# A change to a kernel

A Trainium2 kernel in raw Bass. Each change is traced through the code before it is run; then its result is given, and at the end why.

## The inputs

From the reference program:

~~~python
kernel_name = 'mk_early_fusion_embed_d1_tok_img256_r4_a2ace6'
~~~

The reference program's inputs, by name, type and shape:

~~~text
x: float32 [8, 64, 64, 64]
x_txt: int32 [8, 128]
L0_tok_Wq: float32 [64, 64]
L0_tok_bq: float32 [64]
L0_tok_Wk: float32 [64, 64]
L0_tok_bk: float32 [64]
L0_tok_Wv: float32 [64, 64]
L0_tok_bv: float32 [64]
L0_tok_Wo: float32 [64, 64]
L0_tok_bo: float32 [64]
L0_txt_shared_embedding: float32 [12504, 64]
L0_txt_hash_weights_table: float32 [25000, 2]
L0_attn_Wf: float32 [64, 512]
L0_attn_Uf: float32 [128, 512]
L0_attn_bf: float32 [512]
L0_attn_Wb: float32 [64, 512]
L0_attn_Ub: float32 [128, 512]
L0_attn_bb: float32 [512]
L0_attn_Wd: float32 [256, 512]
L0_attn_Ud: float32 [128, 512]
L0_attn_bd: float32 [512]
L0_attn_Wo: float32 [128, 64]
L0_attn_bo: float32 [64]
L0_ffn_attention_mask: float32 [8, 1, 1, 1024]
L0_ffn_wr: float32 [64, 1]
L0_ffn_br: float32 [1]
L0_ffn_w1: float32 [64, 256]
L0_ffn_b1: float32 [256]
L0_ffn_w2: float32 [256, 64]
L0_ffn_b2: float32 [64]
~~~

## The kernel

This version passes the check below. Parts that the changes do not touch are left out, as marked.

~~~python
from contextlib import ExitStack
import concourse.bass as bass
from concourse import mybir
F32 = mybir.dt.float32
F16 = mybir.dt.float16
BF16 = mybir.dt.bfloat16
I32 = mybir.dt.int32
ALU = mybir.AluOpType
ACT = mybir.ActivationFunctionType
AX = mybir.AxisListType
B, D, W = 8, 64, 64
GS, NH = 8, 8
T_IMG, T_TXT = (W // GS) ** 2, 128
# ... lines 14 to 16 left out
STRIPS = W // GS
SC = GS * B
TOK = T * B
CH_T = 16
CC = CH_T * B
CHUNKS = T // CH_T
TXT_CHUNKS = T_TXT // CH_T
IMG_CHUNKS = T_IMG // CH_T
HALF = T // 2
KEEP = max(1, int(0.5 * T)) - 1
EPS = 1e-5
# ... lines 28 to 32 left out
H_SCALE = 2.0 ** 15
U_SCALE = 2.0 ** 4
X_SCALE = 2.0 ** 12
W_SCALE = H_SCALE * U_SCALE / X_SCALE
SEED_SCALE = 2.0 ** 5
SEED_IDENT = H_SCALE * U_SCALE / SEED_SCALE
Z_ACT = 0.5 / (H_SCALE * U_SCALE)
NEG = -30000.0
ROOT_MAGIC = float(0x5f3759df)
GELU_C, GELU_S = 0.044715, 0.7978845608028654
PA = {}
_at = 0
for _name, _n in (("ident", 128), ("wq", 128), ("wk", 128), ("headmask", 16), ("bq", 1), ("res0", D), ("res1", D),
                  ("Uf", 512), ("Ub", 512), ("Wx2", 1024),
                  ("Ud", 512), ("Wd0", 512), ("Wd1", 512), ("bd", 4), ("Wo", D), ("w2a", 128), ("w2b", 128), ("b2", 1),
                  ("before", HALF)):
# ... lines 49 to 55 stand in the diff
    PB[_name] = (_at, _at + _n)
    _at += _n
PB_N = _at
# ... lines 59 to 63 left out
PC_N = _at
BUFS = 4
EARLY = 2
BLOCKS = PAIRS * 4
def build(nc, xg, xt, ids, table, hashw, packa, packb, packc, biasx, maskc, out):
    with ExitStack() as ctx:
        def sb(name, shape, dt=F32):
            return ctx.enter_context(nc.sbuf_tensor(name, shape, dt))
        def psum(name):
            return ctx.enter_context(nc.psum_tensor(name, [128, 512], F32))
        def sem(name):
            return ctx.enter_context(nc.semaphore(name))
        ca = sb("ca", [128, PA_N])
        cb = sb("cb", [65, PB_N])
        cc = sb("cc", [D, PC_N])
        bw = sb("bw", [128, 2 * 512])
        mk = sb("mk", [2, 640], F16)
        def A(name, rows=128):
            return ca[0:rows, PA[name][0]:PA[name][1]]
        def Bc(name, rows=D):
            return cb[0:rows, PB[name][0]:PB[name][1]]
        def Cc(name):
            return cc[:, PC[name][0]:PC[name][1]]
        X = sb("X", [128, BUFS, BLOCKS * 128])
# ... lines 88 to 91 left out
        qm = sb("qm", [128, 512])
        qk = sb("qk", [128, 512])
# ... lines 94 to 110 left out
        hidx = sb("hidx", [128, 2 * B], I32)
        widx = sb("widx", [128, B], I32)
        emb = sb("emb", [128, 2, TXT_CHUNKS, D])
        hwt = sb("hwt", [128, TXT_CHUNKS, 2])
        txt = sb("txt", [128, TXT_CHUNKS, D])
        sqT = sb("sqT", [D, T_IMG * B])
        spread = sb("spread", [128, T_IMG * B])
        xs = sb("xs", [128, T_IMG * B])
# ... lines 119 to 129 stand in the diff
        WC = sb("WC", [128, 2 * 512], F16)
        ident16 = sb("ident16", [128, 128], F16)
        Ua = sb("Ua", [128, 3 * 512], F16)
        Ul = sb("Ul", [128, 3 * 512], F16)
        Wda = sb("Wda", [128, 2 * 512], F16)
        Wdl = sb("Wdl", [128, 2 * 512], F16)
        G = [sb(f"G{d}", [128, 2, 5, B]) for d in range(2)]
# ... lines 137 to 139 left out
        ha = [sb(f"ha{d}", [128, B], F16) for d in range(2)]
        hb = [sb(f"hb{d}", [128, B], F16) for d in range(2)]
        zc = sb("zc", [128, 32])
        zcs = [sb(f"zcs{p}", [128, 32], F16) for p in range(2)]
        hist = sb("hist", [128, CC])
        sq = sb("sq", [D, CC])
        cen = sb("cen", [D, CC])
        var, var_nh, rstd, rt, ru, three_half = [sb(n, [128, 1]) for n in ("var", "var_nh", "rstd", "rt", "ru", "three_half")]
        xn = sb("xn", [65, CC])
        h2 = sb("h2", [D, CC])
# ... lines 150 to 161 left out
        ones16 = sb("ones16", [HALF, 2], BF16)
        keep = sb("keep", [128, CHUNKS])
        fin = sb("fin", [128, CHUNKS, D])
# ... lines 165 to 172 stand in the diff
            "zgfi zo gates ogate prod cell osc tanhc ha hfull hb".split())}
# ... lines 174 to 188 stand in the diff
            if count > 0:
                queue.wait_ge(semaphore, count)
# ... lines 191 to 196 left out
        def txt_cols(tile, rows, j):
            return tile[rows, T_IMG * B + j * 512:T_IMG * B + j * 512 + 512]
# ... lines 199 to 213 stand in the diff
        def own(i):
            return wrow[0:HALF, i * HALF * B:(i + 1) * HALF * B].rearrange("p (t b) -> p t b", b=B)
        def rival(j, n):
            return wcol[:, 8 * j:8 * j + 8].rearrange("p (o b) -> p o b", o=1).broadcast_to([HALF, n, B])
# ... lines 218 to 229 left out
        def _(sp):
            def pixels(n):
                after(sp, S["qsum"], n - BUFS + 1)
                after(sp, S["score_mm"], n - BUFS + 1)
                sp.dma_start(X[:, n % BUFS, :], xg[n]).then_inc(s_xg[n % BUFS], 16)
            def pixel_rows(n):
                after(sp, S["y_mm"], n - BUFS + 1)
                sp.dma_start(XT[:, n % BUFS, :], xt[n]).then_inc(s_xt[n % BUFS], 16)
            sp.dma_start(idx_i[:, :], ids).then_inc(s_ids, 16)
            sp.dma_start(ca[:, 0:PA_STRIP], packa[:, 0:PA_STRIP]).then_inc(s_ca, 16)
            pixels(0)
            sp.dma_start(mk[:, :], maskc).then_inc(s_mask, 16)
            sp.wait_ge(S["memset"], 1)
# ... lines 243 to 276 stand in the diff
                ins.then_inc(S["hash"], 1)
                pool.wait_ge(S["hash"], done[0])
            def rest(val, m):
                h_(pool.tensor_scalar(hq[:, :], val, 1.0 / m, None, ALU.mult))
                h_(pool.tensor_scalar(hm[:, :], hq[:, :], -float(m), None, ALU.mult))
                h_(pool.tensor_tensor(val, val, hm[:, :], ALU.add))
# ... lines 283 to 301 left out
            h_(pool.tensor_scalar(hp[:, :], hp[:, :], float(HASH_IC), None, ALU.add))
            for k in range(2):
                c = slice(k * B, k * B + B)
                h_(pool.tensor_tensor(hx[:, c], hp[:, c], idf[:, :], ALU.subtract))
                h_(pool.tensor_tensor(hx[:, c], hx[:, c], small[:, :], ALU.mult))
            h_(pool.tensor_tensor(hp[:, :], hp[:, :], hx[:, :], ALU.subtract))
# ... lines 308 to 357 stand in the diff
                    for m, (o, a, b, op) in enumerate(((rt, rstd, rstd, ALU.mult), (ru, rt, var_nh, ALU.mult),
                                                       (rt, ru, three_half, ALU.add), (rstd, rt, rstd, ALU.mult))):
                        if 4 * r + m > 0:
                            pool.wait_ge(S["newton"], k * 12 + (4 * r + m))
                        pool.tensor_tensor(o[:, :], a[:, :], b[:, :], op).then_inc(S["newton"], 1)
# ... lines 363 to 367 left out
        def _(pe):
            def mm(o, l, r, start=True, stop=True):
                return pe.matmul(o, l, r, start=start, stop=stop, skip_group_check=True)
# ... lines 371 to 404 left out
            def sums_out(n):
# ... lines 406 to 408 left out
                for j in range(4):
                    last = pe.transpose(p_x0[:, j * 128:j * 128 + 128], yrow[:, j * 128:j * 128 + 128], A("ident"))
                last.then_inc(S["yt_mm"], 1)
            def attn_out(n):
# ... lines 413 to 419 left out
                for q in range(4):
                    last = mm(zB[0:D, 0:64], M2[:, q * 64:q * 64 + 64], ysb[:, q * 64:q * 64 + 64], start=False)
                last.then_inc(S["o_mm"], 1)
            def value_out_weights():
                pe.wait_ge(s_cc, 16)
                for half in range(2):
                    mm(p_x1[half * D:half * D + D, 0:256], Cc("wv"), Cc("woh")[:, half * 256:half * 256 + 256], start=True)
                mm(p_x1[0:D, 256:257], Cc("wo"), Cc("bv"), start=False).then_inc(S["m2_mm"], 1)
            def centre(c0, c1, o):
# ... lines 429 to 457 stand in the diff
                    query_key(i + 2)
                if 0 <= i + 1 < STRIPS:
                    probs_out(i + 1)
                if 0 <= i + 2 < STRIPS:
# ... lines 462 to 467 stand in the diff
                    query(i + 3)
                if i == -1:
                    value_out_weights()
                if 0 <= i + 1 < STRIPS:
# ... lines 472 to 474 left out
                if i == 4:
                    pe.wait_ge(s_cb, 16)
                    pe.wait_ge(S["m2"], 1)
                    pe.wait_ge(S["btok"], 1)
# ... lines 479 to 501 stand in the diff
                return o_bank[d][:, 0:B] if g == 3 else z_bank[d][:, g * B:g * B + B]
            def seed(rows, t):
                pe.wait_ge(L["gates"][0], t + 1)
                for part in range(2):
                    mm(zA[:, 0:24], ident16[:, :], rows(part)[:, 0:24], start=(part == 0))
                pe.wait_ge(L["ogate"][0], t + 1)
# ... lines 508 to 519 left out
            def recur(d, net, t):
                def high(g):
                    for part in (Ua, Ul):
                        mm(z(g, d), U(part, net, g), ha[d][:, :], start=False)
                def low(g):
# ... lines 525 to 529 left out
                for g in range(3):
                    last = low(g)
                last.then_inc(L["zgfi"][d], 1)
                low(3).then_inc(L["zo"][d], 1)
            def enc_body(c, ahead, extra=None):
                for u in range(CH_T):
                    t = c * CH_T + u
# ... lines 537 to 546 stand in the diff
            pe.wait_ge(S["bias_lo"], 2)
            pe.wait_ge(S["ua"], 2)
            pe.wait_ge(S["ul"], 2)
            pe.wait_ge(S["h1"], STRIPS)
            pe.wait_ge(S["tt_copy"], 2)
# ... lines 552 to 558 stand in the diff
            enc_body(CHUNKS - 1, False)
# ... lines 560 to 567 stand in the diff
                for d in range(2):
                    c = slice(d * 512 + g * 128, d * 512 + g * 128 + 128)
                    for part, state in ((Wda, ha), (Wdl, ha), (Wda, hb)):
                        last = mm(p_t[:, 8 * g:8 * g + 8], part[:, c], state[d][:, :],
                                  start=(g == 0 and d == 0 and part is Wda and state is ha))
            last.then_inc(S["lat"], 1)
# ... lines 574 to 634 left out
        def _(act):
# ... lines 636 to 652 left out
            def sums(n):
# ... lines 654 to 656 left out
                for j in range(4):
                    last = act.activation(yrow[:, j * 128:j * 128 + 128], zA[:, j * 128:j * 128 + 128], ACT.Copy,
                                          scale=rsum[:, n % 2, j:j + 1])
                last.then_inc(S["yrow"], 1)
            def sums_up(n):
                act.wait_ge(S["yt_mm"], n + 1)
                after(act, S["o_mm"], n)
                for half in range(2):
                    last = act.copy(ysb[half * D:half * D + D, :].rearrange("c (q e n) -> c e q n", q=4, e=2)[:, 0, :, :],
                                    p_x0[UP, :].rearrange("c (n m) -> c m n", m=16)[:, 4 * half:4 * half + 4, :])
                last.then_inc(S["ys_up"], 1)
            def scaled(dst, src, n, scale, done):
                act.activation(g_block(dst, n), g_block(src, n), ACT.Copy, scale=2.0 * scale).then_inc(done, 1)
                act.activation(fio_blocks(dst, n), fio_blocks(src, n), ACT.Copy, scale=scale).then_inc(done, 1)
            def squares(q, c0, c1, o):
                act.wait_ge(S["cen"], q)
                act.activation(sqT[:, c0 * CC:c1 * CC], o[0:D, c0 * CC:c1 * CC], ACT.Square).then_inc(S["sq"], 1)
            def roots(q, c0, c1, o):
# ... lines 675 to 685 stand in the diff
            scaled(WC[DOWN, :], bw[DOWN, :], 2, W_SCALE, S["bias_hi"])
# ... lines 687 to 694 stand in the diff
                    probs(i + 1)
                if i == -1:
# ... lines 697 to 703 stand in the diff
                    exps(i + 2)
                if i == 4:
                    squares(1, 0, EARLY, p_cen)
# ... lines 707 to 728 stand in the diff
                act.activation(G[d][:, par, 1:4, :], z_bank[d][:, 0:3 * B].rearrange("p (g b) -> p g b", g=3), ACT.Tanh,
                               scale=Z_ACT).then_inc(L["gates"][d], 1)
                act.wait_ge(L["zo"][d], t + 1)
                act.activation(G[d][:, par, 4, :], o_bank[d][:, 0:B], ACT.Tanh, scale=Z_ACT).then_inc(L["ogate"][d], 1)
                act.wait_ge(L["cell"][d], t + 1)
                act.activation(tc[d], G[d][:, 1 - par, 0, :], ACT.Tanh, scale=0.5).then_inc(L["tanhc"][d], 1)
            def enc_body(c, extra=None):
# ... lines 736 to 744 stand in the diff
                if u == 1:
                    act.wait_ge(S["fcen"], k + 1)
                    act.activation(sq[:, :], p_small[0:D, 0:CC], ACT.Square).then_inc(S["fsq"], 1)
                    act.copy(cen[:, :], p_small[0:D, 0:CC]).then_inc(S["cenc"], 1)
                elif u == 7:
# ... lines 750 to 773 left out
        def _(v):
# ... lines 775 to 798 left out
            def sums_down(n):
                v.wait_ge(S["yt_mm"], n + 1)
                after(v, S["o_mm"], n)
                for half in range(2):
                    last = v.tensor_copy(
                        ysb[half * D:half * D + D, :].rearrange("c (q e n) -> c e q n", q=4, e=2)[:, 1, :, :],
                        p_x0[DOWN, :].rearrange("c (n m) -> c m n", m=16)[:, 8 + 4 * half:12 + 4 * half, :])
                last.then_inc(S["ys_down"], 1)
            def tokens(n):
                v.wait_ge(S["o_mm"], n + 1)
                for e in range(2):
                    last = v.tensor_scalar(
                        h1T[:, n * SC:n * SC + SC].rearrange("d (j g p e) -> d e j p g", j=4, g=2, e=2)[:, e, :, :, :],
# ... lines 812 to 867 stand in the diff
                                       ALU.subtract).then_inc(done, 1)
                v.scalar_tensor_tensor(fio_blocks(dst, n), fio_blocks(src, n), scale, fio_blocks(high, n), ALU.mult,
                                       ALU.subtract).then_inc(done, 1)
            v.wait_ge(s_ca, 16)
            v.tensor_scalar(bq64[:, :], A("bq"), float(GS * GS), None, ALU.mult).then_inc(S["consts"], 1)
            v.tensor_scalar(hms[:, :], A("headmask"), float(D // NH) ** -0.5 / (GS * GS), None, ALU.mult).then_inc(S["consts"], 1)
            v.wait_ge(S["consts"], 2)
# ... lines 875 to 882 stand in the diff
                    sums_down(i)
                if i + 3 < STRIPS:
# ... lines 885 to 888 left out
                elif i == -1:
                    v.wait_ge(S["m2_mm"], 1)
                    v.wait_ge(S["m2"], 1)
                    v.tensor_scalar(btok[:, :], p_x1[0:D, 256:257], Cc("bo"), None, ALU.add).then_inc(S["btok"], 1)
                if i == 0:
# ... lines 894 to 930 stand in the diff
                                       ALU.mult).then_inc(L["prod"][d], 1)
            def cell(d, t, par):
                v.wait_ge(L["prod"][d], t + 1)
                v.scalar_tensor_tensor(G[d][:, 1 - par, 0, :], prod[d][:, 0, :], 0.5, prod[d][:, 1, :], ALU.mult,
                                       ALU.add).then_inc(L["cell"][d], 1)
# ... lines 936 to 942 left out
                v.tensor_tensor(ha[d][:, :], osc[d][:, :], tc[d], ALU.mult).then_inc(L["ha"][d], 1)
# ... lines 944 to 946 left out
                v.tensor_tensor(hb[d][:, :], h_out, ha[d][:, :], ALU.subtract).then_inc(L["hb"][d], 1)
            def enc_body(c, ahead, extra=None):
                for u in range(CH_T):
                    t, par = c * CH_T + u, u % 2
                    state_high(0, t, H[0][:, :])
                    products(1, t, par)
                    state_low(0, t, H[0][:, :])
# ... lines 954 to 960 stand in the diff
                    state_low(1, t, H[1][:, :])
# ... lines 962 to 971 stand in the diff
            v.wait_ge(S["lat"], 1)
            v.scalar_tensor_tensor(zc[:, :].rearrange("p (g b) -> p g b", g=4), p_t[:, 0:32].rearrange("p (g b) -> p g b", g=4),
                                   SEED_SCALE / (H_SCALE * U_SCALE),
                                   A("bd").rearrange("p (g o) -> p g o", o=1).broadcast_to([128, 4, B]), ALU.mult,
                                   ALU.add).then_inc(S["zc"], 1)
# ... lines 977 to 980 left out
            v.tensor_copy(zcs[0][:, :], zc[:, :]).then_inc(S["zcs"], 1)
            v.wait_ge(S["zcs"], 1)
            v.tensor_tensor(zcs[1][:, :], zc[:, :], zcs[0][:, :], ALU.subtract).then_inc(S["zcs"], 1)
# ... lines 984 to 990 left out
                    v.tensor_scalar(var[:, :], p_a[:, 0:1], EPS, None, ALU.add).then_inc(S["varp"], 1)
# ... lines 992 to 1001 left out
                    v.tensor_tensor(xn[0:D, :], p_a[0:D, CC:2 * CC], cen[:, :], ALU.mult).then_inc(S["xn"], 1)
                elif u == 6:
                    v.wait_ge(S["xn"], k + 1)
                    v.tensor_tensor(parts[0:D, :], h2[:, :], xn[0:D, :], ALU.add).then_inc(S["at"], 1)
# ... lines 1006 to 1030 left out
                        v.tensor_copy(hist[:, 0:B], H[0][:, :]).then_inc(S["first_h"], 1)
# ... lines 1032 to 1161 left out
~~~

## The check

Each version is built for the chip and then run in the instruction-level simulator with its race detector on. The run must end, and the outputs must be finite and agree with the reference within bounds. A version can fail by a data race, a semaphore race, a deadlock, NaN or inf, wrong values, a read of memory that it has not written, or a refusal by the build. The simulator fills memory that was never written with NaN and refuses most reads of bytes that still belong to an earlier tile.

## Change 1, to the kernel above

~~~diff
--- before.py
+++ after.py
@@ -49,7 +49,7 @@
     PA[_name] = (_at, _at + _n)
     _at += _n
 PA_N = _at
-PA_STRIP, PA_ENC = PA["Uf"][0], PA["Ud"][0]
+PA_STRIP, PA_ENC, PA_DEC = PA["Uf"][0], PA["Ud"][0], PA["bd"][0]
 PB = {}
 _at = 0
 for _name, _n in (("center", 128), ("mean", 128), ("boA", 1), ("w1", 256), ("wr", 128)):
@@ -119,11 +119,10 @@
         vcol, vhalf, rcol, rtmp = [sb(n, [128, IMG_CHUNKS]) for n in ("vcol", "vhalf", "rcol", "rtmp")]
         txtn = sb("txtn", [128, TXT_CHUNKS, D])
         txt2 = sb("txt2", [128, TXT_CHUNKS, 2, D])
-        txt_hi = sb("txt_hi", [128, TXT_CHUNKS, D], F16)
         txt_sq = sb("txt_sq", [128, TXT_CHUNKS, D])
-        tmean, tscale = [sb(n, [128, TXT_CHUNKS]) for n in ("tmean", "tscale")]
-        tvar, tv_nh, troot, tr1, tr2, t_three = [sb(n, [128, TXT_CHUNKS + EARLY]) for n in (
-            "tvar", "tv_nh", "troot", "tr1", "tr2", "t_three")]
+        tmean, tssq = [sb(n, [128, TXT_CHUNKS]) for n in ("tmean", "tssq")]
+        tvar, tv_nh, troot, tr2 = [sb(n, [128, TXT_CHUNKS + EARLY]) for n in ("tvar", "tv_nh", "troot", "tr2")]
+        irt, iru, i_three = [sb(n, [128, IMG_CHUNKS - EARLY]) for n in ("irt", "iru", "i_three")]
         XK = sb("XK", [128, TOK], F16)
         XC = sb("XC", [128, TOK], F16)
         WK = sb("WK", [128, 2 * 512], F16)
@@ -165,8 +164,8 @@
         zA, zB, p_small, p_a, p_b, p_x0, p_x1, p_t = [psum(n) for n in (
             "zA", "zB", "p_small", "p_a", "p_b", "p_x0", "p_x1", "p_t")]
         p_x = [p_x0, p_x1]
-        s_ca, s_ce, s_cd, s_cb, s_cc, s_bias, s_mask, s_ids = [sem("s_" + n) for n in (
-            "ca", "ce", "cd", "cb", "cc", "bias", "mask", "ids")]
+        s_ca, s_ce, s_cd, s_cl, s_cb, s_cc, s_bias, s_mask, s_ids = [sem("s_" + n) for n in (
+            "ca", "ce", "cd", "cl", "cb", "cc", "bias", "mask", "ids")]
         s_xg = [sem(f"s_xg{i}") for i in range(BUFS)]
         s_xt = [sem(f"s_xt{i}") for i in range(BUFS)]
         L = {n: [sem(f"s_{n}{d}") for d in range(2)] for n in (
@@ -174,15 +173,13 @@
         S = {n: sem("s_" + n) for n in (
             "consts qsum q_mm qm k_mm qk score_mm negmax exp rsum pt_mm pt y_mm yrow yt_mm ys_up ys_down o_mm h1 "
             "m2_mm m2 btok ident16 wk wc ua ul bias_hi bias_lo "
-            "cen sq var root bc_mm xs xk_img x_img xk_txt x_txt hash hidx gath txt tt_mm tt_copy small_w memset "
-            "tsum tmean tcen tsq tvar tseed tnewton tscale txtn tn_mm spread first_h ud_hi ud_lo lat zc zcs "
-            "f_mm h2 fcen fsq cenc fvar varp vseed newton fbc xn "
+            "cen sq var root bc_mm xs xk_img x_img xk_txt x_txt hash hidx gath_late gath_early txt tt_mm tt_copy small_w memset "
+            "tmul tsum tmean tcen tsq tssq tvar tnewton txtn tn_mm spread first_h ud_hi ud_lo lat zc zcs "
+            "iseed inewton f_mm h2 fcen fsq cenc fvar varp vseed newton fbc xn "
             "r_mm wrow u_mm usq uin uin2 uth ug y2_mm bt at ab_mm ab wc_mm wcol equal beats pool_beats rank keep fin out"
         ).split()}
         block = ctx.enter_context(nc.Block())
-        WEIGHT_PIECES = 8
-        ROOTS = 13
-        NEWTON = 12
+        TEXT_NEWTON = 9
         STEADY = range(-3, STRIPS)
         UP, DOWN = slice(0, D), slice(D, 128)
         def after(queue, semaphore, count):
@@ -199,15 +196,10 @@
         tt_bank = (p_small, p_a)
         tn_bank = (p_t, p_b)
         p_cen = p_x1
-        def decoder_weights(k):
-            if k < 2:
-                c = ((0, 128), (128, 512))[k]
-                return (A("Ud")[:, c[0]:c[1]], Ua[:, 1024 + c[0]:1024 + c[1]], Ul[:, 1024 + c[0]:1024 + c[1]],
-                        U_SCALE * (2 - k))
-            m, c = (k - 2) // 3, ((0, 128), (128, 320), (320, 512))[(k - 2) % 3]
-            at = PA["Wd0"][0] + m * 512
-            return (ca[:, at + c[0]:at + c[1]], Wda[:, m * 512 + c[0]:m * 512 + c[1]],
-                    Wdl[:, m * 512 + c[0]:m * 512 + c[1]], U_SCALE * (2 if (k - 2) % 3 == 0 else 1))
+        LATE = range(EARLY, IMG_CHUNKS)
+        def decoder_weights(part):
+            return ((A("Ud"), Ua[:, 1024:1536], Ul[:, 1024:1536], 1),
+                    (ca[:, PA["Wd0"][0]:PA["Wd1"][1]], Wda[:, :], Wdl[:, :], 2))[part]
         tc = [p_x[d][:, B:2 * B] for d in range(2)]
         z_bank = (zA, p_a)
         o_bank = (zB, p_small)
@@ -243,34 +235,24 @@
             for row in (D, D + 32):
                 sp.dma_start(bw[row:row + 1, :], biasx).then_inc(s_bias, 16)
             pixels(1)
+            sp.dma_start(ca[:, PA_STRIP:PA_ENC], packa[:, PA_STRIP:PA_ENC]).then_inc(s_ce, 16)
             sp.dma_start(cc[:, :], packc).then_inc(s_cc, 16)
             pixel_rows(0)
+            pixels(2)
+            sp.dma_start(ca[:, PA_ENC:PA_DEC], packa[:, PA_ENC:PA_DEC]).then_inc(s_cd, 16)
             sp.dma_start(cb[:, :], packb).then_inc(s_cb, 16)
-            for n in range(2, STRIPS):
+            pixel_rows(1)
+            for n in range(3, STRIPS):
                 pixels(n)
                 pixel_rows(n - 1)
-                if n == STRIPS - 1:
-                    sp.dma_start(ca[:, PA_STRIP:PA_ENC], packa[:, PA_STRIP:PA_ENC]).then_inc(s_ce, 16)
             pixel_rows(STRIPS - 1)
-            sp.dma_start(ca[:, PA_ENC:PA_N], packa[:, PA_ENC:PA_N]).then_inc(s_cd, 16)
+            sp.dma_start(ca[:, PA_DEC:PA_N], packa[:, PA_DEC:PA_N]).then_inc(s_cl, 16)
             store(sp, 0)
             store(sp, 2)
             sp.wait_ge(S["out"], 16 * CHUNKS // STORE_CHUNKS)
         @block.gpsimd
         def _(pool):
             pool.memset(bw[:, :], 0.0).then_inc(S["memset"], 1)
-            for d in range(2):
-                pool.memset(G[d][:, :, 0:4, :], 0.0).then_inc(L["gates"][d], 1)
-                pool.memset(G[d][:, :, 4, :], 0.0).then_inc(L["ogate"][d], 1)
-                pool.memset(ha[d][:, :], 0.0).then_inc(L["ha"][d], 1)
-                pool.memset(hb[d][:, :], 0.0).then_inc(L["hb"][d], 1)
-            pool.memset(three_half[:, :], 1.5).then_inc(S["memset"], 1)
-            pool.memset(t_three[:, :], 1.5).then_inc(S["memset"], 1)
-            pool.memset(ones16[:, :], 1.0).then_inc(S["memset"], 1)
-            pool.wait_ge(S["memset"], 4)
-            pool.memset(xn[64:65, :], 1.0).then_inc(S["memset"], 1)
-            pool.memset(XC[DOWN, :], X_SCALE).then_inc(S["memset"], 1)
-            pool.wait_ge(S["memset"], 6)
             done = [0]
             def h_(ins):
                 done[0] += 1
@@ -308,50 +290,63 @@
             pool.tensor_copy(hidx[:, :], hp[:, :]).then_inc(S["hidx"], 1)
             pool.tensor_scalar(widx[:, :], idf[:, :], float(VOCAB - 1), None, ALU.min).then_inc(S["hidx"], 1)
             pool.wait_ge(S["hidx"], 2)
-            for k in range(TXT_CHUNKS):
+            for k in reversed(range(TXT_CHUNKS)):
+                landed = S["gath_late"] if k >= TXT_CHUNKS // 2 else S["gath_early"]
                 for h in range(2):
                     pool.indirect_dma_start(
                         out=emb[:, h, k, :], out_offset=None, in_=table,
                         in_offset=bass.IndirectOffsetOnAxis(ap=hidx[:, h * B + k:h * B + k + 1], axis=0)
-                    ).then_inc(S["gath"], 16)
+                    ).then_inc(landed, 16)
                 pool.indirect_dma_start(
                     out=hwt[:, k, :], out_offset=None, in_=hashw,
                     in_offset=bass.IndirectOffsetOnAxis(ap=widx[:, k:k + 1], axis=0)
-                ).then_inc(S["gath"], 16)
-            pool.wait_ge(S["gath"], 3 * TXT_CHUNKS * 16)
-            for h in range(2):
-                pool.tensor_tensor(emb[:, h, :, :], emb[:, h, :, :],
-                                   hwt[:, :, h:h + 1].broadcast_to([128, TXT_CHUNKS, D]), ALU.mult).then_inc(S["txt"], 1)
-            pool.wait_ge(S["txt"], 2)
-            pool.tensor_tensor(txt[:, :, :], emb[:, 0, :, :], emb[:, 1, :, :], ALU.add).then_inc(S["txt"], 1)
-            def each(ap):
-                return ap[:, 0:TXT_CHUNKS].rearrange("p (b o) -> p b o", o=1).broadcast_to([128, TXT_CHUNKS, D])
-            pool.wait_ge(S["tsum"], 1)
-            pool.tensor_scalar(tmean[:, :], tmean[:, :], 1.0 / D, None, ALU.mult).then_inc(S["tmean"], 1)
-            pool.wait_ge(S["tmean"], 1)
-            pool.tensor_tensor(txtn[:, :, :], txt[:, :, :], each(tmean), ALU.subtract).then_inc(S["tcen"], 1)
-            pool.wait_ge(S["tcen"], 1)
-            pool.tensor_tensor(txt_sq[:, :, :], txtn[:, :, :], txtn[:, :, :], ALU.mult).then_inc(S["tsq"], 1)
-            pool.wait_ge(S["tseed"], 1)
-            for r in range(3):
-                for m, (o, a, b, op) in enumerate(((tr1, troot, troot, ALU.mult), (tr2, tr1, tv_nh, ALU.mult),
-                                                   (tr1, tr2, t_three, ALU.add), (troot, tr1, troot, ALU.mult))):
-                    pool.tensor_tensor(o[:, :], a[:, :], b[:, :], op).then_inc(S["tnewton"], 1)
-                    pool.wait_ge(S["tnewton"], 4 * r + m + 1)
-            pool.tensor_scalar(tscale[:, :], troot[:, 0:TXT_CHUNKS], X_SCALE, None, ALU.mult).then_inc(S["tscale"], 1)
-            pool.wait_ge(S["tscale"], 1)
-            pool.tensor_tensor(txt2[:, :, 1, :], txtn[:, :, :], each(tscale), ALU.mult).then_inc(S["txtn"], 1)
-            pool.wait_ge(S["txtn"], 1)
-            pool.tensor_copy(txt_hi[:, :, :], txt2[:, :, 1, :]).then_inc(S["txtn"], 1)
-            pool.wait_ge(S["txtn"], 2)
-            pool.tensor_copy(txt2[:, :, 0, :], txt_hi[:, :, :]).then_inc(S["txtn"], 1)
-            pool.tensor_tensor(txt2[:, :, 1, :], txt2[:, :, 1, :], txt_hi[:, :, :], ALU.subtract).then_inc(S["txtn"], 1)
-            pool.wait_ge(s_cd, 16)
+                ).then_inc(landed, 16)
+            half = TXT_CHUNKS // 2
+            def text_centred(n, j):
+                c = slice(j * half, j * half + half)
+                def each(ap):
+                    return ap[:, c].rearrange("p (b o) -> p b o", o=1).broadcast_to([128, half, D])
+                for h in range(2):
+                    pool.tensor_tensor(emb[:, h, c, :], emb[:, h, c, :],
+                                       hwt[:, c, h:h + 1].broadcast_to([128, half, D]), ALU.mult).then_inc(S["tmul"], 1)
+                pool.wait_ge(S["tmul"], 2 * n + 2)
+                pool.tensor_tensor(txt[:, c, :], emb[:, 0, c, :], emb[:, 1, c, :], ALU.add).then_inc(S["txt"], 1)
+                pool.wait_ge(S["tsum"], n + 1)
+                pool.tensor_scalar(tmean[:, c], tmean[:, c], 1.0 / D, None, ALU.mult).then_inc(S["tmean"], 1)
+                pool.wait_ge(S["tmean"], n + 1)
+                pool.tensor_tensor(txtn[:, c, :], txt[:, c, :], each(tmean), ALU.subtract).then_inc(S["tcen"], 1)
+                pool.wait_ge(S["tcen"], n + 1)
+                pool.tensor_tensor(txt_sq[:, c, :], txtn[:, c, :], txtn[:, c, :], ALU.mult).then_inc(S["tsq"], 1)
+            pool.wait_ge(S["gath_late"], 3 * half * 16)
+            text_centred(0, 1)
+            for d in range(2):
+                pool.memset(G[d][:, :, 0:4, :], 0.0).then_inc(L["gates"][d], 1)
+                pool.memset(G[d][:, :, 4, :], 0.0).then_inc(L["ogate"][d], 1)
+                pool.memset(ha[d][:, :], 0.0).then_inc(L["ha"][d], 1)
+                pool.memset(hb[d][:, :], 0.0).then_inc(L["hb"][d], 1)
+            pool.memset(three_half[:, :], 1.5).then_inc(S["memset"], 1)
+            pool.memset(i_three[:, :], 1.5).then_inc(S["memset"], 1)
+            pool.memset(ones16[:, :], 1.0).then_inc(S["memset"], 1)
+            pool.memset(xn[:, :], 1.0).then_inc(S["memset"], 1)
+            pool.memset(XC[:, :], X_SCALE).then_inc(S["memset"], 1)
+            pool.wait_ge(S["gath_early"], 3 * half * 16)
+            text_centred(1, 0)
+            pool.wait_ge(s_cl, 16)
             pool.tensor_scalar(A("bd")[:, 1:4], A("bd")[:, 1:4], SEED_SCALE, None, ALU.mult).then_inc(S["small_w"], 1)
             pool.tensor_scalar(A("bd")[:, 0:1], A("bd")[:, 0:1], 2.0 * SEED_SCALE, None, ALU.mult).then_inc(S["small_w"], 1)
             pool.tensor_scalar(A("Wo"), A("Wo"), 1.0 / H_SCALE, None, ALU.mult).then_inc(S["small_w"], 1)
             for w in ("w2a", "w2b"):
                 pool.tensor_scalar(A(w), A(w), 0.5, None, ALU.mult).then_inc(S["small_w"], 1)
+            late = rcol[:, EARLY:IMG_CHUNKS]
+            pool.wait_ge(S["memset"], 6)
+            pool.wait_ge(S["iseed"], 3)
+            for r in range(3):
+                for m, (o, a, b, op) in enumerate(((irt[:, :], late, late, ALU.mult),
+                                                   (iru[:, :], irt[:, :], vhalf[:, EARLY:IMG_CHUNKS], ALU.mult),
+                                                   (irt[:, :], iru[:, :], i_three[:, :], ALU.add),
+                                                   (late, irt[:, :], late, ALU.mult))):
+                    pool.tensor_tensor(o, a, b, op).then_inc(S["inewton"], 1)
+                    pool.wait_ge(S["inewton"], 4 * r + m + 1)
             def newton(k):
                 pool.wait_ge(S["vseed"], k + 1)
                 for r in range(3):
@@ -429,29 +424,28 @@
                 mm(o[:, c0 * CC:c1 * CC], Bc("center"), h1T[:, c0 * CC:c1 * CC]).then_inc(S["cen"], 1)
             def variances(c0, c1, o):
                 for k in range(c0, c1):
-                    last = mm(o[:, k:k + 1], sqT[:, k * CC:k * CC + CC], Bc("mean")[:, 0:1], start=(k == c0))
+                    last = mm(o[:, k:k + 1], sqT[:, k * CC:k * CC + CC], Bc("mean")[:, 0:1])
                 last.then_inc(S["var"], 1)
             def spread_roots(c0, c1, col, o):
                 for k in range(c0, c1):
-                    last = mm(o[:, k * CC:k * CC + CC], col[:, k - c0:k - c0 + 1].broadcast_to([128, 128]), A("ident"),
-                              start=(k == c0))
+                    last = mm(o[:, k * CC:k * CC + CC], col[:, k - c0:k - c0 + 1].broadcast_to([128, 128]), A("ident"))
                 last.then_inc(S["bc_mm"], 1)
-            def text_raw():
-                pe.wait_ge(S["txt"], 3)
-                pe.wait_ge(S["qm"], STRIPS)
-                pe.wait_ge(S["qk"], STRIPS)
-                for k in range(TXT_CHUNKS):
-                    last = pe.transpose(tt_bank[k // 4][0:D, (k % 4) * 128:(k % 4) * 128 + 128], txt[:, k, :], A("ident"))
+            def text_raw(n, j):
+                pe.wait_ge(S["txt"], n + 1)
+                if n == 0:
+                    pe.wait_ge(S["qk"], STRIPS)
+                else:
+                    pe.wait_ge(S["qm"], STRIPS)
+                for k in range(4 * j, 4 * j + 4):
+                    last = pe.transpose(tt_bank[j][0:D, (k % 4) * 128:(k % 4) * 128 + 128], txt[:, k, :], A("ident"))
                 last.then_inc(S["tt_mm"], 1)
-            def text_normal():
-                pe.wait_ge(S["txtn"], 4)
-                pe.wait_ge(S["exp"], STRIPS)
-                pe.wait_ge(S["pt"], STRIPS)
-                for j in (1, 0):
-                    for k in range(4 * j, 4 * j + 4):
-                        last = pe.transpose(tn_bank[j][:, (k % 4) * 128:(k % 4) * 128 + 128],
-                                            txt2[:, k, :, :].rearrange("p i d -> p (i d)"), A("ident"))
-                    last.then_inc(S["tn_mm"], 1)
+            def text_normal(n, j):
+                pe.wait_ge(S["txtn"], n + 1)
+                pe.wait_ge(S["exp"] if j == 1 else S["pt"], STRIPS)
+                for k in range(4 * j, 4 * j + 4):
+                    last = pe.transpose(tn_bank[j][:, (k % 4) * 128:(k % 4) * 128 + 128],
+                                        txt2[:, k, :, :].rearrange("p i d -> p (i d)"), A("ident"))
+                last.then_inc(S["tn_mm"], 1)
             pe.wait_ge(s_ca, 16)
             for i in STEADY:
                 if 0 <= i + 2 < STRIPS:
@@ -462,6 +456,9 @@
                     if i + 2 == 0:
                         pe.wait_ge(s_mask, 16)
                     scores(i + 2)
+                if i == 5:
+                    pe.wait_ge(S["sq"], 1)
+                    variances(0, EARLY, p_cen[:, 256:258])
                 if 0 <= i < STRIPS:
                     sums_out(i)
                 if i + 3 < STRIPS:
@@ -479,23 +476,24 @@
                     pe.wait_ge(S["h1"], 2 * EARLY)
                     centre(0, EARLY, p_cen)
                 elif i == 5:
-                    pe.wait_ge(S["sq"], 1)
-                    variances(0, EARLY, p_cen[:, 256:258])
-                    text_raw()
+                    text_raw(0, 1)
                 elif i == 6:
-                    pe.wait_ge(S["tnewton"], NEWTON)
+                    text_raw(1, 0)
+                    pe.wait_ge(S["tnewton"], TEXT_NEWTON)
                     spread_roots(0, EARLY, troot[:, TXT_CHUNKS:TXT_CHUNKS + EARLY], p_cen[:, 256:512])
-                    text_normal()
-            def last_chunk(u):
-                if u == 3:
-                    pe.wait_ge(S["h1"], STRIPS)
-                    centre(EARLY, IMG_CHUNKS, p_b)
-                elif u == 5:
-                    pe.wait_ge(S["sq"], 2)
-                    variances(EARLY, IMG_CHUNKS, p_t)
-                elif u == 13:
-                    pe.wait_ge(S["root"], ROOTS)
-                    spread_roots(EARLY, IMG_CHUNKS, rcol[:, EARLY:IMG_CHUNKS], p_t)
+                    text_normal(0, 1)
+            text_normal(1, 0)
+            def beside(hs):
+                for c in LATE:
+                    if hs == 4 + 2 * (c - EARLY):
+                        pe.wait_ge(S["h1"], STRIPS)
+                        centre(c, c + 1, p_b)
+                    elif hs == 12 + 2 * (c - EARLY):
+                        pe.wait_ge(S["sq"], 1 + IMG_CHUNKS - EARLY)
+                        variances(c, c + 1, p_t)
+                    elif hs == 22 + 2 * (c - EARLY):
+                        pe.wait_ge(S["inewton"], 12)
+                        spread_roots(c, c + 1, rcol[:, c:c + 1], p_t)
             def U(part, net, g):
                 return part[:, net * 512 + g * 128:net * 512 + g * 128 + 128]
             def z(g, d):
@@ -537,10 +535,12 @@
                     recur(0, 0, t)
                     inputs(1, t)
                     if extra is not None:
-                        extra(u)
+                        extra(2 * u)
                     recur(1, 1, t)
                     if ahead or u < CH_T - 1:
                         inputs(0, c * CH_T + (u + 1))
+                    if extra is not None:
+                        extra(2 * u + 1)
             pe.wait_ge(S["memset"], 6)
             pe.wait_ge(S["wk"], 2)
             pe.wait_ge(S["wc"], 2)
@@ -552,7 +552,7 @@
             pe.wait_ge(S["x_img"], 1)
             inputs(0, 0)
             pe.wait_ge(S["x_txt"], 2)
-            enc_body(0, True, last_chunk)
+            enc_body(0, True, beside)
             pe.wait_ge(S["x_img"], 2)
             with pe.Fori(1, CHUNKS - 1) as c:
                 enc_body(c, True)
@@ -560,8 +560,8 @@
             for d in range(2):
                 pe.wait_ge(L["ha"][d], T + 1)
                 pe.wait_ge(L["hb"][d], T + 1)
-            pe.wait_ge(S["ud_hi"], WEIGHT_PIECES)
-            pe.wait_ge(S["ud_lo"], WEIGHT_PIECES)
+            pe.wait_ge(S["ud_hi"], 4)
+            pe.wait_ge(S["ud_lo"], 4)
             pe.wait_ge(S["small_w"], 5)
             pe.wait_ge(S["ident16"], 1)
             for g in range(4):
@@ -675,11 +675,11 @@
                 act.wait_ge(S["bc_mm"], q)
                 act.copy(spread[:, c0 * CC:c1 * CC], o[:, c0 * CC:c1 * CC]).then_inc(S["spread"], 1)
             def image_high(q, c0, c1):
-                act.wait_ge(S["xs"], q)
+                act.wait_ge(S["xs"], 1 if q == 1 else IMG_CHUNKS - EARLY + 1)
                 act.copy(XK[:, c0 * CC:c1 * CC], xs[:, c0 * CC:c1 * CC]).then_inc(S["xk_img"], 1)
             def text_high(j):
                 act.wait_ge(S["tn_mm"], 2 - j)
-                act.copy(txt_cols(XK, slice(0, 128), j), tn_bank[j][:, :]).then_inc(S["xk_txt"], 1)
+                act.activation(txt_cols(XK, slice(0, 128), j), tn_bank[j][:, :], ACT.Copy, scale=X_SCALE).then_inc(S["xk_txt"], 1)
             act.wait_ge(s_ca, 16)
             act.activation(ident16[:, :], A("ident"), ACT.Copy, scale=SEED_IDENT).then_inc(S["ident16"], 1)
             act.wait_ge(s_bias, 32)
@@ -687,8 +687,9 @@
             for i in STEADY:
                 if 0 <= i + 2 < STRIPS:
                     query_key(i + 2)
-                if i == 7:
-                    roots(1, 0, EARLY, p_cen[:, 256:512])
+                if i == -2:
+                    act.wait_ge(s_ce, 16)
+                    scaled(WK[:, :], A("Wx2"), 2, W_SCALE, S["wk"])
                 if 0 <= i < STRIPS:
                     sums(i)
                 if 0 <= i + 1 < STRIPS:
@@ -697,7 +698,8 @@
                     act.wait_ge(S["m2_mm"], 1)
                     act.copy(M2[:, :], p_x1[:, 0:256]).then_inc(S["m2"], 1)
                 if i == 7:
-                    scaled(Ua[:, 0:1024], ca[:, PA["Uf"][0]:PA["Ub"][1]], 2, U_SCALE, S["ua"])
+                    roots(1, 0, EARLY, p_cen[:, 256:512])
+                    text_high(1)
                 if 0 <= i < STRIPS:
                     sums_up(i)
                 if 0 <= i + 2 < STRIPS:
@@ -707,22 +709,22 @@
                 elif i == 6:
                     act.wait_ge(S["tt_mm"], 1)
                     act.copy(txt_cols(h1T, UP, 1), tt_bank[1][0:D, :]).then_inc(S["tt_copy"], 1)
-                    act.wait_ge(s_ce, 16)
-                    scaled(WK[:, :], A("Wx2"), 2, W_SCALE, S["wk"])
-            text_high(1)
+                elif i == -2:
+                    scaled(Ua[:, 0:1024], ca[:, PA["Uf"][0]:PA["Ub"][1]], 2, U_SCALE, S["ua"])
+                elif i == -1:
+                    act.wait_ge(s_cd, 16)
+                    for part in range(2):
+                        src, high, _, n = decoder_weights(part)
+                        scaled(high, src, n, U_SCALE, S["ud_hi"])
             image_high(1, 0, EARLY)
             text_high(0)
-            def last_chunk(u):
-                if u == 3:
-                    squares(2, EARLY, IMG_CHUNKS, p_b)
-                elif 4 <= u < 4 + WEIGHT_PIECES:
-                    if u == 4:
-                        act.wait_ge(s_cd, 16)
-                    src, dst, _, scale = decoder_weights(u - 4)
-                    act.activation(dst, src, ACT.Copy, scale=scale).then_inc(S["ud_hi"], 1)
-                elif u == 13:
-                    roots(2, EARLY, IMG_CHUNKS, p_t)
-                elif u == 14:
+            def beside(hs):
+                for c in LATE:
+                    if hs == 8 + 2 * (c - EARLY):
+                        squares(1 + IMG_CHUNKS - EARLY, c, c + 1, p_b)
+                    elif hs == 25 + c - EARLY:
+                        roots(1 + IMG_CHUNKS - EARLY, c, c + 1, p_t)
+                if hs == 28:
                     image_high(2, EARLY, IMG_CHUNKS)
             def step(d, t, par):
                 act.wait_ge(L["zgfi"][d], t + 1)
@@ -736,9 +738,9 @@
                 for u in range(CH_T):
                     for d in range(2):
                         step(d, c * CH_T + u, u % 2)
-                    if extra is not None:
-                        extra(u)
-            enc_body(0, last_chunk)
+                        if extra is not None:
+                            extra(2 * u + d)
+            enc_body(0, beside)
             with act.Fori(1, CHUNKS) as c:
                 enc_body(c)
             def mlp(u, k):
@@ -812,56 +814,73 @@
                         zB[0:D, 32 * e:32 * e + 32].rearrange("d (j p g) -> d j p g", j=4, g=2),
                         btok[:, :], None, ALU.add)
                 last.then_inc(S["h1"], 1)
-            def text_variances():
+            def text_means(n, j):
+                c = slice(4 * j, 4 * j + 4)
+                v.wait_ge(S["txt"], n + 1)
+                v.tensor_reduce(tmean[:, c], txt[:, c, :], AX.X, ALU.add).then_inc(S["tsum"], 1)
+            def text_squares(n, j):
+                c = slice(4 * j, 4 * j + 4)
+                v.wait_ge(S["tsq"], n + 1)
+                v.tensor_reduce(tssq[:, c], txt_sq[:, c, :], AX.X, ALU.add).then_inc(S["tssq"], 1)
+            def text_roots():
                 v.wait_ge(S["var"], 1)
                 v.tensor_scalar(tvar[:, TXT_CHUNKS:], p_cen[:, 256:256 + EARLY], EPS, None, ALU.add).then_inc(S["tvar"], 1)
-                v.wait_ge(S["tsq"], 1)
-                v.tensor_reduce(tmean[:, :], txt_sq[:, :, :], AX.X, ALU.add).then_inc(S["tvar"], 1)
+                v.wait_ge(S["tssq"], 2)
+                v.tensor_scalar(tvar[:, 0:TXT_CHUNKS], tssq[:, :], 1.0 / D, EPS, ALU.mult, ALU.add).then_inc(S["tvar"], 1)
                 v.wait_ge(S["tvar"], 2)
-                v.tensor_scalar(tvar[:, 0:TXT_CHUNKS], tmean[:, :], 1.0 / D, EPS, ALU.mult, ALU.add).then_inc(S["tvar"], 1)
-                v.wait_ge(S["tvar"], 3)
                 v.tensor_scalar(tr2[:, :].bitcast(I32), tvar[:, :].bitcast(I32), 1, None,
                                 ALU.logical_shift_right).then_inc(S["tvar"], 1)
                 v.tensor_scalar(tv_nh[:, :], tvar[:, :], -0.5, None, ALU.mult).then_inc(S["tvar"], 1)
+                v.wait_ge(S["tvar"], 3)
+                v.tensor_scalar(troot[:, :].bitcast(I32), tr2[:, :].bitcast(I32), -1.0, ROOT_MAGIC, ALU.mult,
+                                ALU.add).then_inc(S["tvar"], 1)
                 v.wait_ge(S["tvar"], 5)
-                v.tensor_scalar(troot[:, :].bitcast(I32), tr2[:, :].bitcast(I32), -1.0, ROOT_MAGIC, ALU.mult,
-                                ALU.add).then_inc(S["tseed"], 1)
-            rd = [0]
-            def r_(ins):
-                rd[0] += 1
-                ins.then_inc(S["root"], 1)
-            def root():
-                v.wait_ge(S["root"], rd[0])
-            def root_guess(q, c0, c1, o):
-                c = slice(c0, c1)
-                v.wait_ge(S["var"], q)
-                r_(v.tensor_scalar(vcol[:, c], o[:, c], EPS, None, ALU.add))
-                r_(v.tensor_scalar(vhalf[:, c], o[:, c], EPS, -0.5, ALU.add, ALU.mult))
-                root()
-                r_(v.tensor_scalar(rtmp[:, c].bitcast(I32), vcol[:, c].bitcast(I32), 1, None, ALU.logical_shift_right))
-                root()
-                r_(v.tensor_scalar(rcol[:, c].bitcast(I32), rtmp[:, c].bitcast(I32), -1.0, ROOT_MAGIC, ALU.mult, ALU.add))
-                root()
-            def root_better(c0, c1):
-                c = slice(c0, c1)
-                r_(v.tensor_tensor(rtmp[:, c], rcol[:, c], rcol[:, c], ALU.mult))
-                root()
-                r_(v.tensor_tensor(rtmp[:, c], rtmp[:, c], vhalf[:, c], ALU.mult))
-                root()
-                r_(v.scalar_tensor_tensor(rcol[:, c], rtmp[:, c], 1.5, rcol[:, c], ALU.add, ALU.mult))
-                root()
+                for r in range(3):
+                    v.tensor_tensor(tr2[:, :], troot[:, :], troot[:, :], ALU.mult).then_inc(S["tnewton"], 1)
+                    v.wait_ge(S["tnewton"], 3 * r + 1)
+                    v.tensor_tensor(tr2[:, :], tr2[:, :], tv_nh[:, :], ALU.mult).then_inc(S["tnewton"], 1)
+                    v.wait_ge(S["tnewton"], 3 * r + 2)
+                    v.scalar_tensor_tensor(troot[:, :], tr2[:, :], 1.5, troot[:, :], ALU.add, ALU.mult).then_inc(S["tnewton"], 1)
+                    v.wait_ge(S["tnewton"], 3 * r + 3)
+            def text_scaled(j):
+                half = TXT_CHUNKS // 2
+                for i in range(2):
+                    last = v.tensor_tensor(
+                        txt2[:, j * half:j * half + half, i, :], txtn[:, j * half:j * half + half, :],
+                        troot[:, j * half:j * half + half].rearrange("p (b o) -> p b o", o=1).broadcast_to([128, half, D]),
+                        ALU.mult)
+                last.then_inc(S["txtn"], 1)
+            late = slice(EARLY, IMG_CHUNKS)
+            def late_root(m):
+                if m == 0:
+                    v.wait_ge(S["var"], IMG_CHUNKS - EARLY + 1)
+                    v.tensor_scalar(vcol[:, late], p_t[:, late], EPS, None, ALU.add).then_inc(S["iseed"], 1)
+                elif m == 1:
+                    v.tensor_scalar(vhalf[:, late], p_t[:, late], EPS, -0.5, ALU.add, ALU.mult)
+                elif m == 2:
+                    v.wait_ge(S["iseed"], 1)
+                    v.tensor_scalar(rtmp[:, late].bitcast(I32), vcol[:, late].bitcast(I32), 1, None,
+                                    ALU.logical_shift_right).then_inc(S["iseed"], 1)
+                elif m == 3:
+                    v.wait_ge(S["iseed"], 2)
+                    v.tensor_scalar(rcol[:, late].bitcast(I32), rtmp[:, late].bitcast(I32), -1.0, ROOT_MAGIC, ALU.mult,
+                                    ALU.add).then_inc(S["iseed"], 1)
             def normalised(q, c0, c1, o):
                 c = slice(c0 * CC, c1 * CC)
                 v.wait_ge(S["spread"], q)
                 v.scalar_tensor_tensor(xs[:, c], o[:, c], X_SCALE, spread[:, c], ALU.mult, ALU.mult).then_inc(S["xs"], 1)
             def image_low(q, c0, c1):
                 c = slice(c0 * CC, c1 * CC)
-                v.wait_ge(S["xs"], q)
+                v.wait_ge(S["xs"], 1 if q == 1 else IMG_CHUNKS - EARLY + 1)
+                v.wait_ge(S["memset"], 6)
                 v.tensor_copy(XC[UP, c], xs[UP, c])
                 v.wait_ge(S["xk_img"], q)
                 v.tensor_tensor(XK[DOWN, c], xs[DOWN, c], XK[DOWN, c], ALU.subtract).then_inc(S["x_img"], 1)
-            def text_copy(j):
-                v.wait_ge(S["xk_txt"], 2 - j)
+            def text_copy(n, j):
+                v.wait_ge(S["xk_txt"], n + 1)
+                v.scalar_tensor_tensor(txt_cols(XK, DOWN, j), tn_bank[j][DOWN, :], X_SCALE, txt_cols(XK, DOWN, j), ALU.mult,
+                                       ALU.subtract)
+                v.wait_ge(S["memset"], 6)
                 v.tensor_copy(txt_cols(XC, UP, j), txt_cols(XK, UP, j)).then_inc(S["x_txt"], 1)
             def lows(dst, src, high, n, scale, done):
                 v.scalar_tensor_tensor(g_block(dst, n), g_block(src, n), 2.0 * scale, g_block(high, n), ALU.mult,
@@ -875,8 +894,22 @@
             for i in STEADY:
                 if 0 <= i + 1 < STRIPS:
                     recips(i + 1)
+                if i == 5:
+                    text_squares(1, 0)
+                    text_roots()
                 if i + 3 < STRIPS:
                     group_sums(i + 3)
+                if i == -2:
+                    v.wait_ge(S["wk"], 2)
+                    lows(WC[UP, :], A("Wx2", D), WK[UP, :], 2, W_SCALE, S["wc"])
+                elif i == -1:
+                    v.wait_ge(S["ua"], 2)
+                    lows(Ul[:, 0:1024], ca[:, PA["Uf"][0]:PA["Ub"][1]], Ua[:, 0:1024], 2, U_SCALE, S["ul"])
+                elif i == 0:
+                    v.wait_ge(S["ud_hi"], 4)
+                    for part in range(2):
+                        src, high, low, n = decoder_weights(part)
+                        lows(low, src, high, n, U_SCALE, S["ud_lo"])
                 if 0 <= i + 2 < STRIPS:
                     maxima(i + 2)
                 if 0 <= i < STRIPS:
@@ -894,37 +927,29 @@
                     v.wait_ge(S["btok"], 1)
                 if 0 <= i < STRIPS:
                     tokens(i)
-                if i == 4:
-                    v.wait_ge(S["txt"], 3)
-                    v.tensor_reduce(tmean[:, :], txt[:, :, :], AX.X, ALU.add).then_inc(S["tsum"], 1)
+                if i == 3:
+                    text_means(0, 1)
+                elif i == 4:
+                    text_squares(0, 1)
+                    text_means(1, 0)
                 elif i == 5:
-                    text_variances()
-                    v.wait_ge(S["tt_mm"], 1)
+                    text_scaled(1)
+                elif i == 6:
+                    text_scaled(0)
+                    normalised(1, 0, EARLY, p_cen)
+                    v.wait_ge(S["tt_mm"], 2)
                     v.tensor_copy(txt_cols(h1T, UP, 0), tt_bank[0][0:D, :]).then_inc(S["tt_copy"], 1)
-                elif i == 6:
-                    v.wait_ge(S["wk"], 2)
-                    lows(WC[UP, :], A("Wx2", D), WK[UP, :], 2, W_SCALE, S["wc"])
-            v.wait_ge(S["ua"], 2)
-            lows(Ul[:, 0:1024], ca[:, PA["Uf"][0]:PA["Ub"][1]], Ua[:, 0:1024], 2, U_SCALE, S["ul"])
-            normalised(1, 0, EARLY, p_cen)
+                    text_copy(0, 1)
             image_low(1, 0, EARLY)
-            text_copy(1)
-            text_copy(0)
-            def last_chunk(u):
-                if u == 5:
-                    root_guess(2, EARLY, IMG_CHUNKS, p_t)
-                elif u in (6, 7, 8):
-                    root_better(EARLY, IMG_CHUNKS)
-                elif u == 14:
-                    normalised(2, EARLY, IMG_CHUNKS, p_b)
-                elif u == 15:
+            text_copy(1, 0)
+            def beside(hs):
+                for c in LATE:
+                    if hs == 26 + c - EARLY:
+                        normalised(c, c, c + 1, p_b)
+                if 15 <= hs < 19:
+                    late_root(hs - 15)
+                elif hs == 30:
                     image_low(2, EARLY, IMG_CHUNKS)
-                if u == 8:
-                    assert rd[0] == ROOTS
-                if 6 <= u < 6 + WEIGHT_PIECES:
-                    src, high, dst, scale = decoder_weights(u - 6)
-                    v.wait_ge(S["ud_hi"], u - 5)
-                    v.scalar_tensor_tensor(dst, src, scale, high, ALU.mult, ALU.subtract).then_inc(S["ud_lo"], 1)
             def products(d, t, par):
                 v.wait_ge(L["gates"][d], t + 2)
                 v.scalar_tensor_tensor(prod[d][:, :, :], G[d][:, par, 2:4, :], 1.0, G[d][:, par, 0:2, :], ALU.add,
@@ -954,7 +979,7 @@
                     cell(1, t, par)
                     scaled_o(1, t, par)
                     if extra is not None:
-                        extra(u)
+                        extra(2 * u)
                     state_high(1, t, H[1][:, :])
                     if ahead or u < CH_T - 1:
                         products(0, c * CH_T + (u + 1), 1 - par)
@@ -962,10 +987,12 @@
                     if ahead or u < CH_T - 1:
                         cell(0, c * CH_T + (u + 1), 1 - par)
                         scaled_o(0, c * CH_T + (u + 1), 1 - par)
+                    if extra is not None:
+                        extra(2 * u + 1)
             products(0, 0, 0)
             cell(0, 0, 0)
             scaled_o(0, 0, 0)
-            enc_body(0, True, last_chunk)
+            enc_body(0, True, beside)
             with v.Fori(1, CHUNKS - 1) as c:
                 enc_body(c, True)
             enc_body(CHUNKS - 1, False)
~~~

### Trace

1. Hunks in order.
 - PA_DEC splits the packa load; `s_cl` is added.
 - `txt_hi`, `tscale`, `tr1`, `t_three` go; `tssq`, `irt`, `iru`, `i_three` arrive.
 - Semaphores `gath_late`, `gath_early`, `tmul`, `tssq`, `iseed`, `inewton` replace `gath`, `tseed`, `tscale`.
 - `decoder_weights` becomes two parts.
 - SP loads are reordered; Pool memsets move behind half the text.
 - Pool: text in two halves, late image Newton.
 - PE: `start=` defaults, halved `text_raw`/`text_normal`, `beside` on half steps.
 - ACT: weights move to i=-2 and -1, `text_high` scales by X_SCALE.
 - V: text roots, `text_scaled`, `late_root`, new `text_copy`, `beside`.

2. Sizes: T_IMG=64, IMG_CHUNKS=4, TXT_CHUNKS=8, CC=128, LATE=(2,3). New tiles are a few columns, while `txt_hi` frees 1 KiB. Semaphores grow by three, and the names total roughly 150, under the 256 on the core, of which some are reserved.

3. Are loaded slices waited for? Uf, Ub, Wx2 lie in PA_STRIP:PA_ENC; ACT waits `s_ce` at i=-2. Ud, Wd0, Wd1 lie in PA_ENC:PA_DEC; ACT waits `s_cd` at i=-1. The tail bd, Wo, w2a, w2b, b2, before follows Pool's `s_cl` wait, then `small_w` 5 on PE, then `lat`. V reads WK after `wk` 2, Ua after `ua` 2, and the decoder after `ud_hi` 4 (two increments in each of two `scaled` calls). `ud_lo` also ends at 4, and PE waits for 4. `g_block` is not printed, but its 128/384 split matches the removed (0,128),(128,512) pieces.

4. Can SP block these? `s_ce` is issued after pixels(1) and `s_cd` after pixels(2), both before any BUFS wait (n-3 > 0 begins at n=4). V's wait at i=-2 is met by ACT after query_key(0), which of the group sums needs only group_sums(0). At i=-1, `ua` follows exps(0), served by maxima(0). At i=0, `ud_hi` follows exps(1), served by maxima(1). No cycle.

5. Gathers: k=7..4 increment `gath_late` by 3*16 each, 192 in all; k=3..0 do the same on `gath_early`. Each wait is for the full sum, so partial DMA increments cannot satisfy it. For n=0, j=1: `tmul` 2, `txt` 1, `tsum` 1, `tmean` 1, `tcen` 1, `tsq` 1; for n=1: 4, 2, 2, 2, 2, 2. Every Pool read of a Pool result stands behind a wait. The `txt` read for centring is covered through V's `tsum`.

6. Memsets: bw 1, three_half 2, i_three 3, ones16 4, xn 5, XC 6. The memsets now cover all rows of xn and XC. Could a V write be overwritten? Both `image_low` and `text_copy` wait `memset` 6 before touching XC; xn writes come later on V. Pool waits 6 before reading i_three and three_half. G, ha and hb keep their first increments of 1.

7. `text_roots`: tvar increments 1 and 2, wait 2; shift 3, half 4, wait 3; seed 5, wait 5. The third is always the shift, because V is a strict FIFO. Newton makes 9 increments with a wait after each; TEXT_NEWTON=9. tssq is read after 2, and p_cen after `var` 1.

8. Does V at i=5 hang on `var`? PE issues the variances after scores(7), needing `sq` 1 from ACT's i=4 tail and `cen` from PE's i=4. group_sums(7) ran at i=4. Pool's second half needs `tsum` 2 from V's i=4. It closes.

9. At i=6 V waits `spread` 1. ACT gives it at i=7 after sums(7), whose y product belongs to PE's i=6 and whose recips(7) opened V's i=6. PE's spread needs `tnewton` 9 from V's i=5. ACT's text_high(1) needs `tn_mm` 1, hence `txtn` 1, also from i=5. V then needs `tt_mm` 2, from PE's i=6, and `xk_txt` 1. No later V instruction is required.

10. Banks: p_a is refilled after `qk` 8 and p_small after `qm` 8; p_b after `exp` 8 and p_t after `pt` 8. Formerly each pair waited on both semaphores. Whether these match is decided by unprinted strip lines; the names q/k, score/exp and pt fit. PE's later `tt_copy` 2 and `x_txt` 2 protect reuse by the encoder.

11. Values: both halves of txt2 now hold txtn*troot. After transposing, ACT writes f16(4096*v) to all 128 rows; DOWN becomes 4096*v minus that value, the low part. XC UP copies the high part. The magnitude is at most about 8*4096=32768, below the fp16 limit. The new operation has one PSUM input, which is legal. Its XK write has no increment, but the XC copy behind it on V carries `x_txt`.

12. Start flags: first_mm clears bits rather than data (the Trainium skill's PSUM page). Columns k and blocks k*128 are disjoint and never accumulated, so earlier columns survive.

13. Late image: centre at hs 4 and 6 makes `cen` 3; ACT squares at 8 and 10 make `sq` 3; variances at 12 and 14 make `var` 3. V reads at hs 15 and 16 and makes `iseed` 3 by 18. vhalf has no increment but precedes the shift in the FIFO. Pool makes `inewton` 12, and PE spreads at 22 and 24, giving `bc_mm` 3. ACT roots follow at 25 and 26 with wait 3, making `spread` 3. V normalises at 26 (wait 2) and 27 (wait 3), making `xs` 3. ACT image_high runs at 28, V image_low at 30.

14. Half-step cycles? ACT hs 25 follows step(1,12), while PE hs 24 precedes recur(1,1,12), so it is earlier. V hs 27 follows cell(0,14); ACT hs 26 follows step(0,13). ACT hs 28 needs V's hs 27, already reachable. V hs 15 needs PE's hs 14, which precedes recur(1,1,7). Late columns begin at t=32, after `x_img` 2.

15. p_t reuse: variances are read before `iseed` 3, and spreads follow `inewton` 12. p_b is rewritten only after `x_txt` 2. rcol passes V, Pool, PE under `iseed` and `inewton`.

16. Forecast: every traced chain closes. The riskiest new access is the text refill of p_a and p_b under a single semaphore each, closed by `pe.wait_ge(S["qk"], STRIPS)` and `S["exp"] if j == 1`, with the bank map as the residual doubt. A pass is expected.

Verdict before the run: it passes the check (chance of passing: 83 in 100).

### Result

The version passed the check. It also gave the right result on a Trainium2 chip.

## Why change 1 passed

A near version failed with a data race:

~~~text
PsumBankConflict: PSUM bank conflict (core 0): Activation READ(p_b) and the earlier PE WRITE(p_b) both use PSUM bank 4, partitions 0-31, and nothing orders them: the earlier instruction is PE instruction #566 and engine Activation is only synchronized with PE instructions through #557.
Prior Instruction I-1124 :  PE Matmult wait:S[s_h1]>=8 out=[dt.float32@p_b_set+384:[[512, 128], [1, 128]]] in=[dt.float32@h1T_set+384:[[1536, 64], [1, 128]], dt.float32@cb_set:[[641, 64], [1, 128]]] start_tensor_calc=True stop_tensor_calc=True tile_size=(64, 128) tile_position=(0, 0)  update:S[s_cen]++1
[cut]
~~~

From that version to this one:

~~~diff
--- before.py
+++ after.py
@@ -489,8 +489,8 @@
                         pe.wait_ge(S["h1"], STRIPS)
                         centre(c, c + 1, p_b)
-                    elif hs == 10 + 2 * (c - EARLY):
-                        pe.wait_ge(S["sq"], c)
+                    elif hs == 12 + 2 * (c - EARLY):
+                        pe.wait_ge(S["sq"], 1 + IMG_CHUNKS - EARLY)
                         variances(c, c + 1, p_t)
-                    elif hs == 24 + 2 * (c - EARLY):
+                    elif hs == 22 + 2 * (c - EARLY):
                         pe.wait_ge(S["inewton"], 12)
                         spread_roots(c, c + 1, rcol[:, c:c + 1], p_t)
@@ -721,9 +721,9 @@
             def beside(hs):
                 for c in LATE:
-                    if hs == 6 + 2 * (c - EARLY):
-                        squares(c, c, c + 1, p_b)
-                    elif hs == 26 + 2 * (c - EARLY):
-                        roots(c, c, c + 1, p_t)
-                if hs == 30:
+                    if hs == 8 + 2 * (c - EARLY):
+                        squares(1 + IMG_CHUNKS - EARLY, c, c + 1, p_b)
+                    elif hs == 25 + c - EARLY:
+                        roots(1 + IMG_CHUNKS - EARLY, c, c + 1, p_t)
+                if hs == 28:
                     image_high(2, EARLY, IMG_CHUNKS)
             def step(d, t, par):
@@ -945,9 +945,9 @@
             def beside(hs):
                 for c in LATE:
-                    if hs == 28 + c - EARLY:
+                    if hs == 26 + c - EARLY:
                         normalised(c, c, c + 1, p_b)
-                if 14 <= hs < 18:
-                    late_root(hs - 14)
-                elif hs == 31:
+                if 15 <= hs < 19:
+                    late_root(hs - 15)
+                elif hs == 30:
                     image_low(2, EARLY, IMG_CHUNKS)
             def products(d, t, par):
~~~

The easiest break is PSUM bank `p_b` in the late image work. PE runs `centre(c, c + 1, p_b)` for c = 2 and 3, at hs 4 and 6, writing different columns of one bank. ACT then reads that bank.

The near version called `squares(c, c, c + 1, p_b)`. Its first call therefore waited only for `cen` 2, which covers `centre(2, 3, p_b)`, while the `p_b+384` matmul of `centre(3, 4, p_b)` could still be writing. The message names that matmul, PE #566, with `update:S[s_cen]++1`. ACT was synchronized only through #557, nine instructions earlier. That is too close to be the first late centring, because two `recur` calls lie between the two centrings; it is likely the last matmul of `recur(0, 0, 3)`, whose `zo` the ACT `step(0, 3)` awaits. The reader is likely `squares(2, ...)`.

The passing version calls `squares(1 + IMG_CHUNKS - EARLY, c, c + 1, p_b)`, so both reads wait for `cen` 3 (1 early + 2 late). `roots(1 + IMG_CHUNKS - EARLY, c, c + 1, p_t)` likewise waits for `bc_mm` 3. With the near form, `bc_mm` 2 would leave the second spread into `p_t` unordered; that pair has no run.

The deciding rule comes from the message and from the Trainium skill's PSUM page: two engines need ordering per bank and quadrant, even at disjoint columns. Later, `normalised` reads `p_b` behind `spread`, which ACT raises only after `cen` 3 and `bc_mm` 3.

The trace in hindsight. The forecast was right, but the deciding pair was not tested. Step 13 came nearest: it counts `cen` 3 and says squares run at hs 8 and 10, yet never states that both wait for `cen` 3 or why the shared bank `p_b` demands it. It does record "wait 3" for roots, without the bank reason.

Step 2 is false: "Semaphores grow by three". The S table gains six names and loses three, and `s_cl` adds one, so growth is four. The printed tables now give 139, still under the 256 on the core, of which some are reserved.

Step 4's "needs only group_sums(0)" and step 9's placing of the y product rested on left-out lines, as did step 10's bank map. The pass supports all three for this build. Step 16 named the text refills as riskiest; the near run points to the late image bank instead.

To carry over. When work on one PSUM bank is split into column pieces, check that a second engine's first read waits for the last piece already issued into that bank, not only for the piece it reads.
